# A change to a kernel

A Trainium2 kernel in raw Bass. Each change is traced through the code before it is run; then its result is given, and at the end why.

## The inputs

The reference program's inputs, by name, type and shape:

~~~text
x: float32 [4, 512, 512]
ctx_1024: float32 [4, 512, 256]
fside_BxSx2_0: float32 [4, 512, 2]
L0_attn_Wq: float32 [512, 512]
L0_attn_Wk: float32 [512, 512]
L0_attn_Wv: float32 [512, 512]
L0_attn_Wbeta: float32 [16, 512]
L0_attn_Wg1: float32 [32, 512]
L0_attn_Wg2: float32 [512, 32]
L0_attn_g_norm: float32 [512]
L0_attn_Wo: float32 [512, 512]
L0_xattn_in_proj_w: float32 [512, 256]
L0_xattn_conv_w: float32 [512, 1, 4]
L0_xattn_conv_b: float32 [512]
L0_xattn_x_proj_w: float32 [48, 512]
L0_xattn_dt_proj_w: float32 [512, 16]
L0_xattn_dt_proj_b: float32 [512]
L0_xattn_A_log: float32 [512, 16]
L0_xattn_D: float32 [512]
L0_ffn_up_weight: float32 [2048, 512]
L0_ffn_down_weight: float32 [512, 2048]
L0_ffn_up_scale: float32 [2048]
L0_ffn_down_scale: float32 [512]
L0_ffn_output_scale: float32 [1]
L1_attn_w_qkv: float32 [512, 1536]
L1_attn_b_qkv: float32 [1536]
L1_attn_pool_q: float32 [4, 512]
L1_attn_w_lm_qkv: float32 [512, 1536]
L1_attn_b_lm_qkv: float32 [1536]
L1_attn_w_lm_out: float32 [512, 512]
L1_attn_b_lm_out: float32 [512]
L1_attn_w_l2t_q: float32 [512, 512]
L1_attn_b_l2t_q: float32 [512]
L1_attn_w_l2t_out: float32 [512, 512]
L1_attn_b_l2t_out: float32 [512]
L1_attn_w_lm_kv: float32 [512, 1024]
L1_attn_b_lm_kv: float32 [1024]
L1_attn_w_out: float32 [512, 512]
L1_attn_b_out: float32 [512]
L1_attn_w_gate: float32 [512, 32]
L1_attn_b_gate: float32 [32]
L1_xattn_Wq: float32 [512, 512]
L1_xattn_Wkv: float32 [256, 1024]
L1_xattn_Wout: float32 [512, 512]
L1_xattn_bout: float32 [512]
L1_ffn_w1: float32 [1408, 512]
L1_ffn_w2: float32 [1408, 512]
L1_ffn_w3: float32 [512, 1408]
~~~

## The kernel

This version passes the check below. Parts that the changes do not touch are left out, as marked.

~~~python
from contextlib import ExitStack
import numpy as np
import concourse.bass as bass
from concourse import mybir
F32 = mybir.dt.float32
BF16 = mybir.dt.bfloat16
F32R = mybir.dt.float32r
ALU = mybir.AluOpType
ACT = mybir.ActivationFunctionType
AX = mybir.AxisListType
P = 128
B, L, D = 4, 512, 512
T = L // P
C = D // P
# ... lines 15 to 20 left out
        self.nc, self.ctx, self.stages, self.per, self.unrolled = nc, ctx, stages, per, unrolled
# ... lines 22 to 46 left out
    def at(self, name, k=None):
# ... lines 48 to 50 left out
    def on(self, name, turn, k=None):
        per = self.s.per.get(name, 1)
        return self.s[name], self.s.base(name) + turn * per + (per if k is None else k)
    def at_all(self, name):
        return self.s[name], self.s.base(name) + self.s.per.get(name, 1)
    def at_last_turn(self, name):
        return self.at(name, 0)
    def up(self, name, by=1):
        sem = self.s[name]
        self.s.risen[name] += by
        self.s.total[name] = self.s.total.get(name, 0) + by * (1 if isinstance(self.b, int) else B)
        if self.name == "pool" and by == 16:
            self.s.by_pool_dma.add(name)
        return sem, by
# ... lines 65 to 71 left out
class Ring:
    def __init__(self, stage, ps, first, count, plan, width=1):
        self.stage, self.ps, self.first, self.count, self.width = stage, ps, first, count, width
        self.index, self.by, per = {}, [], {}
        for i, (name, eng) in enumerate(plan):
            per[eng] = per.get(eng, 0) + 1
            self.index[name] = i
            self.by.append((eng, per[eng]))
        self.per = per
    def bank(self, name):
        at = self.first + self.index[name] % self.count * self.width
        return self.ps[:, at, :] if self.width == 1 else self.ps[:, at:at + self.width, :]
    def at_free(self, pe, name):
        i = self.index[name]
        if i >= self.count:
            eng, k = self.by[i - self.count]
        else:
            last = max(j for j in range(len(self.by)) if j % self.count == i)
            eng, k = self.by[last][0], 0
        return pe.at(f"{self.stage}_emptied_by_{eng}", k)
    def at_filled(self, eng, name):
        return eng.at(f"{self.stage}_filled", self.index[name] + 1)
    def at_emptied(self, eng, name):
        by, k = self.by[self.index[name]]
        return eng.at(f"{self.stage}_emptied_by_{by}", k)
    def at_all_emptied(self, pe):
        return [pe.at(f"{self.stage}_emptied_by_{eng}", k) for eng, k in self.per.items()]
    def fill(self, pe, name):
        rise = pe.up(f"{self.stage}_filled")
        assert pe.s.risen[f"{self.stage}_filled"] == self.index[name] + 1, name
        return rise
    def empty(self, eng, name):
        rise = eng.up(f"{self.stage}_emptied_by_{eng.name}")
        assert (eng.name, eng.s.risen[f"{self.stage}_emptied_by_{eng.name}"]) == self.by[self.index[name]], name
        return rise
class Arena:
    def __init__(self, tensor, start=0, place=None):
        self.t, self.at, self.place = tensor, start, place
# ... lines 110 to 129 left out
        self.at = at
# ... lines 131 to 141 left out
        ps = ring.bank(("xT", t))
# ... lines 143 to 148 left out
        ps = ring.bank((name, t))
        act.e.activation(
            dst[:, :, t * P:(t + 1) * P], ps.rearrange("p (c n) -> p c n", c=C), ACT.Copy).then_inc(*ring.empty(act, (name, t)))
def pe_project(pe, ring, name, lhsT, rhs, chunks, n=BANK, first=None):
    pe.e.wait_ge(*ring.at_free(pe, name))
    ps = ring.bank(name)
    m = lhsT(0).shape[-1]
    for k in range(chunks):
        ins = pe.e.matmul(ps[:m, :n], lhsT(k), rhs(k), start=(k == 0), stop=(k == chunks - 1))
# ... lines 158 to 162 left out
    ps = ring.bank(name)
# ... lines 164 to 168 left out
class Norm:
# ... lines 170 to 173 left out
        carve = Arena(carve.t, self.AT, carve.place)
# ... lines 175 to 178 left out
    def dve_tile(self, dve, r, t):
        dve.e.bn_stats(self.stats[:, t, :], r[:, t, :]).then_inc(*dve.up(f"{self.stage}_stats"))
# ... lines 181 to 195 left out
    def dve_scale(self, dve, r, out):
        s = self.stage
        dve.e.wait_ge(*dve.at(f"{s}_std"))
        dve.e.reciprocal(self.rstd, self.std).then_inc(*dve.up_step(s))
        dve.e.wait_ge(*dve.at_step(s))
        for t in range(T):
            dve.e.tensor_scalar(out[:, t, :], r[:, t, :], self.mv[:, t, 0:1],
                                         self.rstd[:, t:t + 1], ALU.subtract, ALU.mult).then_inc(*dve.up(f"{s}_normed"))
# ... lines 204 to 230 left out
    def sp_next(self, sp, dead, reads, b=0):
        assert dead[0] <= self.next.early_from and self.next.early_end <= dead[1], (dead, self.next.early_from, self.next.early_end)
        for at in reads:
# ... lines 234 to 246 left out
class Delta(Stage):
# ... lines 248 to 253 left out
    G, E = 4, 2
    Q, NQ = 32, 4
    PAIRS = B * 2
    N = T * 8
    STEPS = T * NQ
    def __init__(self, io, carve, ps, x_in, x_out):
        s = self
        s.io, s.x_in, s.x_out, s.ps = io, x_in, x_out, ps
        W = s.E * P
        s.wq, s.wk, s.wv, s.xT = (carve(C, D) for _ in range(4))
        s.dead = (0, carve.at)
        s.wo = carve(C, D)
# ... lines 266 to 269 left out
        s.ident, s.bm, s.gm = carve(P), carve(P), carve(s.G)
# ... lines 271 to 290 left out
        s.norm = Norm("delta", carve)
        s.ring = Ring("delta", ps, 0, 6, list(s.plan()))
# ... lines 293 to 329 left out
        for dst, src in ((s.wg2[:s.HD, :], "A_Wg2T"), (s.gn, "A_gn"), (s.bm, "c_block32"), (s.gm, "c_group32"),
                         (s.m_strict, "c_strict32"), (s.m_causal, "c_causal32"), (s.id32, "c_id32")):
            sp.e.dma_start(dst, io[src]).then_inc(*sp.up(w, 16))
        for dst, src in ((s.wq, "A_WqT"), (s.wv, "A_WvT"), (s.wo, "A_WoT")):
# ... lines 334 to 351 left out
    def pieces(self, n):
        return range(5 * (n - 1), min(5 * n, self.PIECES)) if n else range(0)
# ... lines 354 to 402 left out
    def sp_store(self, sp, b):
        s = self
        for t in range(T):
            sp.e.wait_ge(*sp.on("delta_normed", b, t + 1))
            sp.e.dma_start(s.x_out[b][t * P:(t + 1) * P], s.x[:, b % 2, t]).then_inc(*sp.up("delta_stored", 16))
# ... lines 408 to 459 left out
        s, e, R = self, pe.e, self.ring
# ... lines 461 to 469 left out
        ps = R.bank(("beta", b))
# ... lines 471 to 475 left out
    def pe_k(self, pe, n):
        s, R, cols = self, self.ring, self.columns(n)
# ... lines 478 to 487 left out
        s, e, R = self, pe.e, self.ring
# ... lines 489 to 511 left out
        s, R = self, self.ring
# ... lines 513 to 520 left out
        s, R = self, self.ring
# ... lines 522 to 525 left out
        s, e, R = self, pe.e, self.ring
# ... lines 527 to 546 left out
    def pe_fill(self, pe, n):
        s, e, R, cols = self, pe.e, self.ring, self.columns(n)
# ... lines 549 to 588 left out
        s, e, R = self, pe.e, self.ring
# ... lines 590 to 613 left out
        s, e, R = self, pe.e, self.ring
# ... lines 615 to 622 left out
        ps = R.bank(name).rearrange("p (t w) -> p t w", t=2)[:, t % 2]
# ... lines 624 to 628 left out
        for at in range(8):
# ... lines 630 to 669 left out
        s, e, R = self, act.e, self.ring
# ... lines 671 to 685 left out
        s, e, R = self, act.e, self.ring
# ... lines 687 to 696 left out
        s, e, R = self, act.e, self.ring
# ... lines 698 to 706 left out
        s, R = self, self.ring
# ... lines 708 to 714 left out
        s, e, R = self, act.e, self.ring
# ... lines 716 to 723 left out
    def act_fill(self, act, n):
        s, e, R = self, act.e, self.ring
# ... lines 726 to 730 left out
        pieces = s.pieces(n)
# ... lines 732 to 834 left out
        s, R = self, self.ring
# ... lines 836 to 838 left out
        at = lambda v, c: v.rearrange("p (t h) j -> p t h j", t=T)[:, :, c * s.G:(c + 1) * s.G, :]
# ... lines 840 to 851 left out
        s, R = self, self.ring
# ... lines 853 to 856 left out
        ps = R.bank(("V", n, h)).rearrange("p (t w) -> p t w", t=2)
        dve.e.tensor_tensor(w(s.bv[:, 2 * h:2 * h + 2]), w(ps), spread(s.beta[:, 2 * h:2 * h + 2, s.heads(n)], 3, s.HD), ALU.mult).then_inc(*R.empty(dve, ("V", n, h)))
    def dve_causal(self, dve, n, c):
        s, R = self, self.ring
# ... lines 861 to 863 left out
        ps = R.bank(("PT", n, c)).rearrange("p (t h j) -> p t h j", t=T, h=s.G)
# ... lines 865 to 867 left out
        s, e, R = self, dve.e, self.ring
# ... lines 869 to 891 left out
        s, R = self, self.ring
# ... lines 893 to 898 left out
        ps = R.bank(("o", p, h)).rearrange("p (t w) -> p t w", t=2)
# ... lines 900 to 915 left out
        s, R = self, self.ring
# ... lines 917 to 925 left out
class Scan(Stage):
# ... lines 927 to 929 left out
    N, R, K = 16, 16, 4
    CC = 2
    W = 2
    G = 8
# ... lines 934 to 945 left out
        s.io, s.x_in, s.x_out, s.ps = io, x_in, x_out, ps
        s.pad, s.early_from = s.K - 1, carve.at
        s.wi, s.ctx, s.wk = carve(s.CC, D), carve(s.CC, s.pad + L), carve(s.K, s.CC, len(s.PE_CONV) * P)
        s.up = carve(len(s.POOL_CONV), s.pad + L)
# ... lines 950 to 952 left out
        s.ident = carve(P)
# ... lines 954 to 964 left out
        s.norm = Norm("scan", carve)
# ... lines 966 to 984 left out
        for dst, src in ((s.cw, "B_conv"), (s.cb, "B_convb"), (s.dtb, "B_dtb"), (s.A, "B_Alog"), (s.Dp, "B_D")):
# ... lines 986 to 1014 left out
        sp.b = b
# ... lines 1016 to 1018 left out
    def pe_in(self, pe, b, c, half=None):
# ... lines 1020 to 1027 left out
        bank = s.ps[:, s.FRONT if b else c, :]
# ... lines 1029 to 1066 left out
        ins = e.tensor_tensor(s.dt[:, b % 2, c] if last else s.taps[:, 0], s.taps[:, 0], s.taps[:, k], ALU.add)
# ... lines 1068 to 1103 left out
        sp.b = b
        sp.e.wait_ge(*sp.at("scan_xd"))
        sp.e.dma_start(s.io["d_bc"][b].rearrange("a n l -> (a n) l"), s.xd[s.R:s.R + 2 * s.N, :]).then_inc(*sp.up("scan_bc_kept", 16))
    def sp_rows(self, sp, b, g):
        s = self
        sp.b = b
        if g == 0:
            sp.e.wait_ge(*sp.at("scan_bc_kept"))
        turn = b * s.G + g
        if turn >= s.SLOTS:
            eb, eg = divmod(turn - s.SLOTS, s.G)
            sp.b = eb
            sp.e.wait_ge(*sp.at("scan_hC", (C - 1) * s.G + eg + 1))
            sp.b = b
        src = spread(s.io["d_bc"][b][:, g * s.W:(g + 1) * s.W, :], 0, P)
        sp.e.dma_start(s.bc[:, turn % s.SLOTS], src).then_inc(*sp.up(f"scan_rows{g}", 16))
# ... lines 1120 to 1176 left out
    def dve_drive(self, dve, b, c, g):
        s = self
        dve.b = b
        i, turn = (b * C + c) * s.G + g, b * s.G + g
# ... lines 1181 to 1210 left out
    def pool_weigh(self, pool, b, c, g):
        s = self
        pool.b = b
        i, k, turn = (b * C + c) * s.G + g, c * s.G + g + 1, b * s.G + g
# ... lines 1215 to 1235 left out
        sp.b = b
# ... lines 1237 to 1262 left out
        bank = s.ps[:, s.TAIL if b < B - 1 else t, :]
# ... lines 1264 to 1284 left out
    def dve_shift(self, dve, b):
        s, norm = self, self.norm
# ... lines 1287 to 1297 left out
    def sp_store(self, sp, b):
        s = self
        sp.b = b
        for t in range(T):
            sp.e.wait_ge(*sp.at("scan_normed", k=t + 1))
            sp.e.dma_start(s.x_out[b][t * P:(t + 1) * P], s.x[:, b % 2, t]).then_inc(*sp.up("scan_stored", 16))
# ... lines 1304 to 1437 left out
class SignFFN(Stage):
# ... lines 1439 to 1448 left out
        s.io, s.x_in, s.x_out = io, x_in, x_out
        s.early_from = carve.at
        first = carve(2, C, 512, dt=F32R)
        s.us, s.ident = carve(s.FC), carve(P)
# ... lines 1453 to 1456 left out
        s.w, s.wq = carve(s.WF), carve(s.WF, dt=BF16)
# ... lines 1458 to 1460 left out
        s.up = [first[:, 0], first[:, 1], second[:, 0], second[:, 1]]
# ... lines 1462 to 1467 left out
        s.norm = Norm("sign", carve)
        s.ring = Ring("sign", ps, 0, 8, list(s.plan()))
# ... lines 1470 to 1533 left out
        s, R = self, self.ring
# ... lines 1535 to 1542 left out
        s, e, R = self, pe.e, self.ring
# ... lines 1544 to 1548 left out
        ps = R.bank(("up", b, m))
# ... lines 1550 to 1554 left out
        s, e, R = self, pe.e, self.ring
        pe.e.wait_ge(*R.at_free(pe, ("y", b, t)))
        ps = R.bank(("y", b, t))
# ... lines 1558 to 1564 left out
        s, R = self, self.ring
# ... lines 1566 to 1570 left out
        s, R = self, self.ring
# ... lines 1572 to 1588 left out
        s, e, R = self, act.e, self.ring
# ... lines 1590 to 1612 left out
        act.e.activation(s.wq, s.w, ACT.Copy, bias=-ROUND).then_inc(*act.up("sign_quantised"))
# ... lines 1614 to 1616 left out
    def dve_x(self, dve, b, t):
        s, R = self, self.ring
# ... lines 1619 to 1621 left out
        cols = slice(t * P, (t + 1) * P)
        ps = R.bank(("xT", b, t)).rearrange("p (c n) -> p c n", c=C)
# ... lines 1624 to 1626 left out
        e.tensor_tensor(low, ps, high.bitcast(F32), ALU.subtract).then_inc(*R.empty(dve, ("xT", b, t)))
    def dve_h(self, dve, b, m):
        s, R = self, self.ring
# ... lines 1630 to 1633 left out
        s, e, R = self, dve.e, self.ring
# ... lines 1635 to 1651 left out
    def dve_mean(self, dve, i):
        s, e, R = self, dve.e, self.ring
        one = slice(i, i + 1)
# ... lines 1655 to 1668 left out
        s, e, R = self, dve.e, self.ring
# ... lines 1670 to 1696 left out
class Landmark(Stage):
# ... lines 1698 to 1726 left out
        s.io, s.x_in, s.x_out = io, x_in, x_out
        s.w = carve(s.SLOTS, C, D)
        s.bv, s.blv, s.bgv, s.bo, s.bg = carve(D), carve(D), carve(D), carve(D), carve(s.H)
# ... lines 1730 to 1732 left out
        s.x, s.wg, s.ident = carve(T, D), carve(C, s.H), carve(P)
        s.bq, s.bk, s.blq, s.bl2q, s.pool, s.bm16 = carve(C), carve(C), carve(C), carve(C), carve(C, s.M), carve(s.HC)
        s.dead_from = carve.at
        s.wk, s.wq, s.cos, s.sin = carve(C, D), carve(C, D), carve(L), carve(L)
        s.early_end = carve.at
        s.xT, s.raw, s.sw, s.m1 = carve(C, L), carve(2, L), carve(2, L), carve(L)
# ... lines 1739 to 1783 left out
    def item(self, i, n=None):
# ... lines 1785 to 1881 left out
    def sp_store(self, sp, b):
        s = self
        for t in range(T):
            sp.e.wait_ge(*sp.on("landmark_normed", b, t + 1))
            sp.e.dma_start(s.x_out[b][t * P:(t + 1) * P], s.x[:, t]).then_inc(*sp.up("landmark_stored", 16))
# ... lines 1887 to 2165 left out
    def pe_global(self, pe, b, k):
        s, e, R = self, pe.e, self.ring
        i = s.item(k + 2, s.NG)
        if i is not None:
            half, t = divmod(i, T)
# ... lines 2171 to 2183 left out
        if k - 1 in (T, 2 * T):
            half = k // T - 1
# ... lines 2186 to 2269 left out
    def act_exp(self, act, b, i):
        s, j = self, b * self.N + i
        act.e.wait_ge(*s.ring.at_emptied(act, ("s", b, i)))
        if i >= 3:
            act.e.wait_ge(*s.ring.at_filled(act, ("t", b, i - 3)))
        elif b:
            act.e.wait_ge(*s.ring.at_filled(act, ("gt", b - 1, s.NG - 1)))
        act.e.activation(s.p[:, i % 3], s.sc[:, i % 2], ACT.Exp).then_inc(*act.up("landmark_p"))
# ... lines 2278 to 2292 left out
    def act_global(self, act, b, k):
        s, e, R = self, act.e, self.ring
        i = s.item(k - 1, s.NG)
        if i is not None:
            name = ("gt", b, i)
            half, t = divmod(i, T)
# ... lines 2299 to 2516 left out
    def dve_global(self, dve, b, k):
# ... lines 2518 to 2520 left out
        if i is not None:
            half, t = divmod(i, T)
# ... lines 2523 to 2532 left out
            e.scalar_tensor_tensor(gs, gs, s.EPS, s.rgate[:, b % 2, t, 16 * half:16 * half + 16], ALU.max, ALU.mult).then_inc(*dve.up_step(st))
# ... lines 2534 to 2536 left out
        if i is not None:
# ... lines 2538 to 2542 left out
            s.dve_shift(dve, sc, R.bank(name), None, s.mx[:, i % 2], 16, s.NL).then_inc(*R.empty(dve, name))
        if k - 1 in (T, 2 * T):
            for c in range(k // T * 2 - 2, k // T * 2):
                dve.e.wait_ge(*R.at_filled(dve, ("go", b, c)))
                dve.e.wait_ge(*s.ro.at_emptied(dve, ("o", b, c)))
                e.tensor_tensor(s.lT[:, c], s.lT[:, c], R.bank(("go", b, c)), ALU.add).then_inc(*R.empty(dve, ("go", b, c)))
    def dve_y(self, dve, b, t):
# ... lines 2550 to 2552 left out
        e.tensor_tensor(s.x[:, t], s.x[:, t], R.bank(("y", b, t)), ALU.add).then_inc(*R.empty(dve, ("y", b, t)))
# ... lines 2554 to 2559 left out
    def dve_scale(self, dve, b):
        dve.b = b
        self.norm.dve_scale(dve, self.x, self.x)
        dve.b = 0
    def dve_all(self, dve):
# ... lines 2565 to 2588 left out
        s.dve_scale(dve, B - 1)
class Cross(Stage):
    name, pool_works, unrolled, PLACED = "cross", True, True, True
    H, DH = 32, 16
    CC = 2
    Q_PARTS = (0, 0, 1)
    K_PARTS = (0, 1, 0)
    N = 3 * 16
    UNITS, HU = 4 * B, 8
# ... lines 2598 to 2603 stand in the diff
    EARLY = ("cross_weights", "cross_x", "cross_pos", "cross_ctx")
    RING = ("cross_filled", "cross_emptied_by_act", "cross_emptied_by_dve", "cross_max_filled", "cross_max_emptied_by_dve",
            "cross_exp_filled", "cross_exp_emptied_by_act", "cross_av_filled", "cross_av_emptied_by_act", "cross_dve_step", "cross_pool_step")
    BY_BATCH = ("cross_x", "cross_pos", "cross_ctx", "cross_sines", "cross_residual", "cross_biased", "cross_stored", "cross_normed",
                "cross_var", "cross_std", "cross_stats", "cross_aggregated")
    def __init__(self, io, carve, ps, x_in, x_out):
        s = self
        s.io, s.x_in, s.x_out, s.ps = io, x_in, x_out, ps
        s.V, s.E = carve(s.SLOTS, T, s.HU, s.VW), carve(2, s.G, L)
        carve.skip_to(Y_AT)
        s.xr, s.bo, s.oS = carve(T, D), carve(D), carve(L)
        s.early_from = carve.at
        s.wq, s.wkv, s.ident, s.freq, s.sign = carve(C, D), carve(s.CC, 2 * D), carve(P), carve(P), carve(1)
        s.x, s.ctx, s.pos = carve(T, D), carve(s.CC, L), carve(L)
        s.early_end = carve.at
# ... lines 2619 to 2625 stand in the diff
        s.parts = carve(2, 2, L, dt=F32R)
        s.mx = carve(2, T, s.HU)
# ... lines 2628 to 2639 stand in the diff
    def iterations(self):
# ... lines 2641 to 2670 stand in the diff
        s.sp_x(sp, 0)
        for dst, src in ((s.freq[:32], "c_freq"), (s.sign, "c_sign")):
            sp.e.dma_start(dst, io[src]).then_inc(*sp.up(w, 16))
        s.sp_ctx(sp, 0)
        for dst, src in ((s.wq, "E_wq"), (s.wkv, "E_wkv")):
            load_weight(sp, w, dst, io[src])
    def sp_before(self, sp):
        s, io = self, self.io
        load_weight(sp, "cross_late", s.wo, io["E_wo"])
        sp.e.dma_start(s.bo, io["E_bo"].partition_broadcast(P)).then_inc(*sp.up("cross_late", 16))
    def sp_x(self, sp, b):
        s = self
        if b:
            sp.e.wait_ge(*s.ring.at_filled(sp, ("xT", b - 1, T - 1)))
            sp.e.wait_ge(*s.ring.at_filled(sp, ("ang", b - 1)))
        sp.e.dma_start(s.x, s.x_in[b].rearrange("(t p) d -> p t d", p=P)).then_inc(*sp.up("cross_x", 16))
        sp.e.dma_start(s.pos[:32], s.io["E_posT"][b]).then_inc(*sp.up("cross_pos", 16))
    def sp_ctx(self, sp, b):
        s = self
        if b:
            sp.e.wait_ge(*s.ring.at_filled(sp, ("V", C * b - 1)))
        sp.e.dma_start(s.ctx, s.io["B_ctxT"][b].rearrange("(c p) l -> p c l", p=P)).then_inc(*sp.up("cross_ctx", 16))
    def sp_rows(self, sp, u, half):
        s = self
        sp.e.wait_ge(*s.ring.at_emptied(sp, ("mT", u, half)))
        for p in range(2):
            at = 64 * p + s.N
            sp.e.dma_start(s.Qs[at:at + 2, u % s.SLOTS, 2 * half:2 * half + 2].bitcast(F32),
                           s.mT[4 * p:4 * p + 4, half, :].bitcast(F32)).then_inc(*sp.up(f"cross_max_rows{half}", 16))
# ... lines 2700 to 2706 left out
    def sp_stack(self, sp, f, w):
# ... lines 2708 to 2713 left out
        if f >= s.SLOTS:
            sp.e.wait_ge(*s.rexp.at_filled(sp, (f - s.SLOTS, s.STEPS - 1)))
# ... lines 2716 to 2723 left out
    def sp_one_rows(self, sp):
        s = self
        sp.e.wait_ge(*sp.at_all("cross_ones"))
        for p in range(2):
            at = 64 * p + s.N
            sp.e.dma_start(s.Ks[at:at + 2].rearrange("p a h l -> p (a h) l").bitcast(F32), spread(s.one[:2], 1, s.SLOTS * s.HU // 2)).then_inc(*sp.up("cross_one_rows", 16))
    def sp_all(self, sp):
# ... lines 2731 to 2734 left out
        for f in range(s.AHEAD):
            for w in range(2):
                if f + 1 < s.AHEAD:
                    s.sp_swap(sp, f + 1, w)
                s.sp_stack(sp, f, w)
                if f + 1 == s.AHEAD and w == 0:
# ... lines 2741 to 2778 stand in the diff
    def rope(self, eng, f, w):
        s, e, R, n = self, eng.e, self.ring, "qk"[w]
        b = f // C
        eng.e.wait_ge(*eng.on("cross_sines", b))
        eng.e.wait_ge(*R.at_emptied(eng, ("ang", b)))
# ... lines 2784 to 2791 left out
        e.tensor_tensor(s.m1[:, w], s.m1[:, w], s.m2[:, w], ALU.add).then_inc(*eng.up(f"cross_rot_{n}"))
# ... lines 2793 to 2796 left out
        e.tensor_copy(hi, s.m1[:, w]).then_inc(*eng.up_step("cross"))
        eng.e.wait_ge(*eng.at_step("cross"))
        e.tensor_tensor(lo, s.m1[:, w], hi.bitcast(F32), ALU.subtract).then_inc(*eng.up(f"cross_parts_{n}"))
    def pool_all(self, pool):
# ... lines 2801 to 2875 stand in the diff
        if m == 0:
            pe.e.wait_ge(*pe.on("cross_stack_q", u))
            pe.e.wait_ge(*pe.on("cross_stack_k", u))
        pe.e.wait_ge(*s.rmax.at_free(pe, (u, m)))
        rows = slice(64 * p, 64 * p + s.N)
        pe.e.matmul(s.rmax.bank((u, m)), s.Qs[rows, slot, hh, t * P:(t + 1) * P], s.Ks[rows, slot, hh, :],
                    start=True, stop=True).then_inc(*s.rmax.fill(pe, (u, m)))
    def head(self, e):
        return e // (self.G * self.KEYS), e // self.G % self.KEYS, e % self.G
    def pe_exp(self, pe, u, i):
        s, slot = self, u % self.SLOTS
        g, k, j = s.head(i)
        if i == u == 0:
            pe.e.wait_ge(*pe.at_all("cross_ones"))
            pe.e.wait_ge(*pe.at_all("cross_one_rows"))
        if k == j == 0:
            pe.e.wait_ge(*pe.on(f"cross_max_rows{g}", u))
        pe.e.wait_ge(*s.rexp.at_free(pe, (u, i)))
        hh, p = 2 * g + j // 2, j % 2
        rows = slice(64 * p, 64 * p + s.N + 2)
        pe.e.matmul(s.rexp.bank((u, i)), s.Ks[rows, slot, hh, k * P:(k + 1) * P], s.Qs[rows, slot, hh, :],
                    start=True, stop=True).then_inc(*s.rexp.fill(pe, (u, i)))
    def pe_values(self, pe, u, g, k):
        s, e = self, pe.e
        if k == 0:
            pe.e.wait_ge(*s.rav.at_free(pe, (u, g)))
            if g == 0:
                pe.e.wait_ge(*s.ring.at_emptied(pe, ("V", u)))
        pe.e.wait_ge(*s.rexp.at_emptied(pe, (u, (g * s.KEYS + k) * s.G + s.G - 1)))
        ps = s.rav.bank((u, g))
        for j in range(s.G):
            ins = e.matmul(ps[32 * j:32 * j + 32, :], s.V[:, u % s.SLOTS, k, s.G * g + j, :], s.E[:, k % 2, j, :], start=(k == 0), stop=(k == s.KEYS - 1))
        if k < s.KEYS - 1:
            ins.then_inc(*pe.up("cross_weighed"))
        else:
            ins.then_inc(*s.rav.fill(pe, (u, g)))
# ... lines 2912 to 2934 stand in the diff
    def act_misc(self, act, name):
        s, e, R = self, act.e, self.ring
        what, u = name[0], name[1]
        if s.EMPTIES[what] != "act":
# ... lines 2939 to 2941 left out
        if what == "xT":
            if name[2] == 0 and u:
                act.e.wait_ge(*R.at_filled(act, ("Rq", C * u - 1)))
            ins = e.activation(s.xT[:, :, name[2] * P:(name[2] + 1) * P], ps.rearrange("p (c n) -> p c n", c=C), ACT.Copy)
        elif what == "ang":
# ... lines 2947 to 2951 left out
        elif what in ("Rq", "Rk"):
            w = "qk".index(what[1])
# ... lines 2954 to 2956 left out
            ins = e.activation(s.raw[:, w], ps, ACT.Copy, scale=(s.DH ** -0.5, 1.0)[w])
        elif what == "V":
            if u >= s.SLOTS:
                act.e.wait_ge(*s.rav.at_filled(act, (u - s.SLOTS, 1)))
            ins = e.activation(s.V[:, u % s.SLOTS, :, :, 0:16], ps.rearrange("p (t h d) -> p t h d", t=T, h=s.HU), ACT.Copy)
        elif what == "mT":
            if u:
# ... lines 2964 to 2972 stand in the diff
        g, k, j = s.head(i)
        if j == 0:
            before = (u * 2 + g) * s.KEYS + k - 2
            if before >= 0:
                bu, bg, bk = before // (2 * s.KEYS), before // s.KEYS % 2, before % s.KEYS
                if bk < s.KEYS - 1:
                    act.e.wait_ge(*act.on("cross_weighed", bu, bg * (s.KEYS - 1) + bk + 1))
                else:
                    act.e.wait_ge(*s.rav.at_filled(act, (bu, bg)))
        act.e.wait_ge(*s.rexp.at_filled(act, (u, i)))
        act.e.activation(s.E[:, k % 2, j], s.rexp.bank((u, i)), ACT.Exp).then_inc(*s.rexp.empty(act, (u, i)))
    def act_av(self, act, u, g):
        s = self
        act.e.wait_ge(*s.rav.at_filled(act, (u, g)))
        last = (u, 0) if g else (u - 1, 1)
        if last[0] >= 0:
            act.e.wait_ge(*s.ring.at_filled(act, ("turn",) + last))
        act.e.activation(s.oS, s.rav.bank((u, g)), ACT.Copy).then_inc(*s.rav.empty(act, (u, g)))
# ... lines 2991 to 3010 stand in the diff
    def dve_before(self, dve):
        s, e = self, dve.e
        e.memset(s.one[:2], 1.0).then_inc(*dve.up("cross_ones"))
        e.memset(s.V[:, :, :, :, 16:17], 1.0).then_inc(*dve.up("cross_ones"))
        e.memset(s.V[:, :, :, :, 17:], 0.0).then_inc(*dve.up("cross_ones"))
        dve.e.wait_ge(*dve.at_all("cross_weights"))
        s.rope(dve, 0, 1)
    def dve_misc(self, dve, name):
        s, e, R = self, dve.e, self.ring
        what, u = name[0], name[1]
        if s.EMPTIES[what] != "dve":
            return
        ps = R.bank(name)
        dve.e.wait_ge(*R.at_filled(dve, name))
        if what == "turn":
            g = name[2]
            v = ps.rearrange("p (t h n) -> p t h n", t=T, h=s.G)
            if g == 0 and u:
                dve.e.wait_ge(*R.at_filled(dve, ("aT", u - 1)))
            if g or u:
                dve.e.wait_ge(*R.at_emptied(dve, ("turn", u, 0) if g else ("turn", u - 1, 1)))
            e.reciprocal(s.rs, v[:, :, :, 16]).then_inc(*dve.up_step("cross"))
            dve.e.wait_ge(*dve.at_step("cross"))
            out = s.at[:, :, 64 * g:64 * g + 64].rearrange("p t (h d) -> p t h d", h=s.G)
# ... lines 3035 to 3044 stand in the diff
                dve.b = 0
    def dve_parts(self, dve, u, half):
        s, e, st = self, dve.e, "cross"
        if u:
            dve.e.wait_ge(*s.ring.at_filled(dve, ("mT", u - 1, half)))
        mx = s.mx[:, u % 2, :, s.G * half:s.G * (half + 1)].rearrange("q t (h p) -> q t p h", p=2)
        dve.e.wait_ge(*s.rmax.at_emptied(dve, (u, (half + 1) * s.STEPS // 2 - 1)))
        hi, lo = s.mp[:, half, :, :, 0, :], s.mp[:, half, :, :, 1, :]
        e.tensor_copy(hi, mx).then_inc(*dve.up_step(st))
        dve.e.wait_ge(*dve.at_step(st))
        e.tensor_tensor(lo, mx, hi.bitcast(F32), ALU.subtract).then_inc(*dve.up(f"cross_max_parts{half}"))
# ... lines 3056 to 3078 stand in the diff
    F = 1408
    FC = F // P
    PARTS = [(0, 512), (512, 512), (1024, 384)]
# ... lines 3082 to 3087 left out
    def __init__(self, io, carve, ps, x_in, x_out):
# ... lines 3089 to 3107 left out
    def steps(self):
# ... lines 3109 to 3124 left out
    def sp_early(self, sp):
        s, io, w = self, self.io, "ternary_weights"
        s.sp_x(sp, 0)
        sp.e.dma_start(s.ident, io["c_masks"][:, 0, :]).then_inc(*sp.up(w, 16))
# ... lines 3129 to 3133 left out
    def sp_x(self, sp, b):
        sp.e.dma_start(self.x[:, b % 3], self.x_in[b].rearrange("(t p) d -> p t d", p=P)).then_inc(*sp.up(f"ternary_x{b}", 16))
    def sp_all(self, sp):
        s = self
        for b in range(B):
            for t in range(T):
                sp.e.wait_ge(*sp.on("ternary_normed", b, t + 1))
                sp.e.dma_start(s.x_out[b][t * P:(t + 1) * P], s.x[:, b % 3, t]).then_inc(*sp.up("ternary_stored", 16))
# ... lines 3142 to 3250 left out
    def dve_hidden(self, dve, i):
# ... lines 3252 to 3263 left out
        one = slice(i % 4, i % 4 + 1)
# ... lines 3265 to 3303 left out
    def dve_scale(self, dve, b):
        x = self.x[:, b % 3]
        dve.b = b
        self.norm.dve_scale(dve, x, x)
        dve.b = 0
STAGES = [Delta, Scan, SignFFN, Landmark, Cross, Ternary]
def build(nc, io, per):
    with ExitStack() as ctx:
# ... lines 3312 to 3331 left out
        def _(e):
# ... lines 3333 to 3343 left out
        def _(e):
# ... lines 3345 to 3354 left out
        def _(e):
# ... lines 3356 to 3365 left out
        def _(e):
# ... lines 3367 to 3376 left out
        def _(e):
# ... lines 3378 to 3479 left out
~~~

## The check

Each version is built for the chip and then run in the instruction-level simulator with its race detector on. The run must end, and the outputs must be finite and agree with the reference within bounds. A version can fail by a data race, a semaphore race, a deadlock, NaN or inf, wrong values, a read of memory that it has not written, or a refusal by the build. The simulator fills memory that was never written with NaN and refuses most reads of bytes that still belong to an earlier tile. The race detector takes semaphore waits and drains, with what follows from them, as order. Queue order serves between TensorE's matmuls and transposes, except in the row-tile case below; on another engine it does not order a compute instruction's write after an earlier compute instruction's read, whatever the distance. It also counts as data races, when nothing orders them, two engines on one PSUM bank and 32-partition quadrant, reads included; two matmuls from different row tiles of one tiling mode into one bank and quadrant; and two Pool instructions in which different Q7 cores both read or both write the same 16 partitions, the cores being counted from each operand's start partition. A wait on an engine's compute instruction covers its earlier compute instructions. Most reads of SBUF or PSUM bytes last written under another tensor's name are refused, padding included.

## Change 1, to the kernel above

~~~diff
--- before.py
+++ after.py
@@ -2598,6 +2598,8 @@
     G = 4
     KEYS = L // P
     STEPS = HU * T
+    PAIRS = STEPS // 2
+    RESIDUAL_AT = (4, 8, 12, 13)
     SLOTS, AHEAD = 4, 3
     VW = 32
     ONCE = ("cross_weights", "cross_late", "cross_ones", "cross_one_rows", "cross_half_pi")
@@ -2619,7 +2621,7 @@
         s.rows_from = carve.at
         s.Qs, s.Ks = carve(s.SLOTS, s.HU // 2, L, dt=F32R), carve(s.SLOTS, s.HU // 2, L, dt=F32R)
         s.rows_to = carve.at
-        s.one = carve(L)
+        s.one = s.E[:2, 0, 0]
         s.wo, s.half_pi, s.xT = carve(C, D), carve(1), carve(C, L)
         s.cos, s.sin = carve(2, L), carve(2, L)
         s.raw, s.m1, s.m2 = carve(2, L), carve(2, L), carve(2, L)
@@ -2628,12 +2630,13 @@
         s.mp = carve(2, T, 2, 2, 2, dt=F32R)
         s.mT = carve(2, L, dt=F32R)
         s.rs = carve(T, s.G)
-        s.at, s.aT = carve(T, P), carve(C, L)
+        s.at, s.aT = carve(T, P), carve(2, C, L)
         s.norm = Norm("cross", carve)
-        s.ring = Ring("cross", ps, 7, 1, [(name, s.EMPTIES[name[0]]) for i in s.iterations() for _, name in s.misc(i)])
         s.rexp = Ring("cross_exp", ps, 0, 3, [((u, e), "act") for u in range(s.UNITS) for e in range(s.STEPS)])
         s.rmax = Ring("cross_max", ps, 3, 3, [((u, m), "dve") for u in range(s.UNITS) for m in range(s.STEPS)])
         s.rav = Ring("cross_av", ps, 6, 1, [((u, g), "act") for u in range(s.UNITS) for g in range(2)])
+        s.misc = [item for i in s.iterations() for item in s.small(i)]
+        s.ring = Ring("cross", ps, 7, 1, [(name, s.EMPTIES[name[0]]) for name, _ in s.misc])
     EMPTIES = {"xT": "act", "ang": "act", "Rq": "act", "Rk": "act", "V": "act", "mT": "act", "turn": "dve", "aT": "act", "y": "dve"}
     def turns(self, name):
         return 1 if name in self.ONCE + self.RING else B if name in self.BY_BATCH else self.UNITS
@@ -2641,30 +2644,44 @@
         return range(-self.AHEAD - 1, self.UNITS + 1)
     def unit(self, u):
         return u if 0 <= u < self.UNITS else None
-    def misc(self, i):
-        s = self
-        f, nb = i + s.AHEAD, (i + s.AHEAD + 1) // C
+    def small(self, i):
+        s = self
+        f, nb, b = i + s.AHEAD, (i + s.AHEAD + 1) // C, i // C - 1
         starts = (i + s.AHEAD + 1) % C == 0 and nb < B
         items = []
+        if s.unit(i) is not None:
+            items.append((("mT", i, 1), [1]))
+        if s.unit(i - 1) is not None:
+            items.append((("turn", i - 1, 1), [2]))
         if s.unit(f) is not None and i != -1:
-            items += [(1, ("Rq", f)), (7, ("Rk", f))]
+            items.append((("Rq", f), [3, 3, 5, 5]))
+        if s.unit(i - 1) is not None:
+            items.append((("aT", i - 1), [6]))
+        if s.unit(f) is not None and i != -1:
+            items.append((("Rk", f), [7, 7]))
+        if s.unit(i + 1) is not None:
+            items.append((("mT", i + 1, 0), [8]))
+        if s.unit(f) is not None:
+            items.append((("V", f), [9, 9]))
         if s.unit(i) is not None:
-            items += [(3, ("mT", i, 1)), (21, ("turn", i, 0))]
-        if s.unit(i - 1) is not None:
-            items += [(5, ("turn", i - 1, 1)), (13 if i > C and i % C == 1 else 11, ("aT", i - 1))]
-        if s.unit(f) is not None:
-            items.append((15, ("V", f)))
-        if s.unit(i + 1) is not None:
-            items.append((19, ("mT", i + 1, 0)))
+            items.append((("turn", i, 0), [10]))
         if i == -2:
-            items += [(25, ("Rq", f + 1)), (27, ("Rk", f + 1))]
+            items += [(("Rq", f + 1), [11, 11, 13, 13]), (("Rk", f + 1), [15, 15])]
         if starts:
-            items.append((17, ("ang", nb)))
-            items += [(at, ("xT", nb, t)) for t, at in enumerate((9, 13, 23, 25))]
-        ends = range(T) if i == s.UNITS else (0, 1) if i > 0 and i % C == 0 else (2, 3) if i > C and i % C == 1 else ()
-        at = (13, 15, 17, 19) if i == s.UNITS else (27, 29, 9, 11)
-        items += [(at[t], ("y", i // C - 1, t)) for t in ends]
-        return sorted(items)
+            items += [(("ang", nb), [11])] + [(("xT", nb, t), [12 + t]) for t in range(T)]
+        if i == s.UNITS:
+            items += [(("y", b, t), [7 + 2 * t] * C) for t in range(T)]
+        elif b >= 0 and i % C:
+            items.append((("y", b, (0, 0, 2, 3)[i % C]), [11, 11, 13, 13]))
+            if i % C == 1:
+                items.append((("y", b, 1), [14, 15, 15, 16]))
+        return [(name, [s.PAIRS * i + at for at in steps]) for name, steps in items]
+    def pieces(self, step):
+        return [(name, k, len(steps)) for name, steps in self.misc for k, at in enumerate(steps) if at == step]
+    def ended(self, step):
+        return [name for name, steps in self.misc if steps[-1] == step]
+    def res(self, b):
+        return (self.xr, self.x)[b % 2]
     def sp_early(self, sp):
         s, io, w = self, self.io, "cross_weights"
         sp.e.dma_start(s.ident, io["c_masks"][:, 0, :]).then_inc(*sp.up(w, 16))
@@ -2741,38 +2758,40 @@
                     s.sp_rows(sp, 0, 0)
         for i in range(s.UNITS + 1):
             f, nb = i + s.AHEAD, i // C + 1
-            if i >= 0 and i % C == 0 and nb < B:
+            if i % C == 0 and nb < B:
                 s.sp_x(sp, nb)
+            if s.unit(i) is not None:
+                s.sp_rows(sp, i, 1)
+            if i % C == 0 and i >= 2 * C:
+                s.sp_store(sp, i // C - 2)
             if s.unit(f) is not None:
                 s.sp_swap(sp, f, 0)
-            if s.unit(i) is not None:
-                s.sp_rows(sp, i, 1)
-            if s.unit(f) is not None:
                 s.sp_swap(sp, f, 1)
-            if i % C == 1 and i > C:
-                s.sp_store(sp, i // C - 1)
-            if s.unit(f) is not None:
                 s.sp_stack(sp, f, 0)
             if s.unit(i + 1) is not None:
                 s.sp_rows(sp, i + 1, 0)
             if s.unit(f) is not None:
                 s.sp_stack(sp, f, 1)
-            if i >= 0 and i % C == 0 and nb < B:
+            if i % C == 0 and nb < B:
                 s.sp_ctx(sp, nb)
-            if i > 0 and i % C == 2:
-                s.sp_residual(sp, i // C)
+            if i in s.RESIDUAL_AT:
+                s.sp_residual(sp, s.RESIDUAL_AT.index(i))
         s.sp_next(sp, (s.rows_from, s.rows_to), [s.rexp.at_filled(sp, (s.UNITS - 1, s.STEPS - 1))], B - 2)
         s.sp_store(sp, B - 1)
     def sp_residual(self, sp, b):
         s = self
+        if b >= 2:
+            sp.e.wait_ge(*sp.on("cross_stored", b - 2))
+        else:
+            sp.e.wait_ge(*s.ring.at_filled(sp, ("xT", B - 1, T - 1) if b else ("xT", 0, T - 1)))
         if b:
-            sp.e.wait_ge(*sp.on("cross_stored", b - 1))
-        sp.e.dma_start(s.xr, s.x_in[b].rearrange("(t p) d -> p t d", p=P)).then_inc(*sp.up("cross_residual", 16))
+            sp.e.wait_ge(*sp.on("cross_biased", b - 1))
+        sp.e.dma_start(s.res(b), s.x_in[b].rearrange("(t p) d -> p t d", p=P)).then_inc(*sp.up("cross_residual", 16))
     def sp_store(self, sp, b):
         s = self
         for t in range(T):
             sp.e.wait_ge(*sp.on("cross_normed", b, t + 1))
-            sp.e.dma_start(s.x_out[b][t * P:(t + 1) * P], s.xr[:, t]).then_inc(*sp.up("cross_stored", 16))
+            sp.e.dma_start(s.x_out[b][t * P:(t + 1) * P], s.res(b)[:, t]).then_inc(*sp.up("cross_stored", 16))
     def pool_before(self, pool):
         s = self
         pool.e.memset(s.half_pi, float(np.pi / 2)).then_inc(*pool.up("cross_half_pi"))
@@ -2801,75 +2820,77 @@
         s = self
         for i in s.iterations():
             f = i + s.AHEAD
+            if i - 1 in s.RESIDUAL_AT:
+                s.pool_bias(pool, s.RESIDUAL_AT.index(i - 1))
             if s.unit(f) is not None:
                 s.rope(pool, f, 0)
                 if f:
                     s.rope(pool, f, 1)
-            if i > 0 and i % C == 3:
-                b = i // C
-                if b == 0:
-                    pool.e.wait_ge(*pool.at_all("cross_late"))
-                pool.e.wait_ge(*pool.on("cross_residual", b))
-                for t in range(T):
-                    pool.e.tensor_tensor(s.xr[:, t], s.xr[:, t], s.bo, ALU.add).then_inc(*pool.up("cross_biased"))
+    def pool_bias(self, pool, b):
+        s = self
+        if b == 0:
+            pool.e.wait_ge(*pool.at_all("cross_late"))
+        pool.e.wait_ge(*pool.on("cross_residual", b))
+        for t in range(T):
+            pool.e.tensor_tensor(s.res(b)[:, t], s.res(b)[:, t], s.bo, ALU.add).then_inc(*pool.up("cross_biased"))
     def pe_before(self, pe):
         pe.e.wait_ge(*pe.at_all("cross_weights"))
-    def pe_misc(self, pe, name):
+    def pe_misc(self, pe, name, piece, pieces):
         s, e, R = self, pe.e, self.ring
         what, u = name[0], name[1]
         ps = R.bank(name)
+        if piece == 0:
+            s.pe_misc_ready(pe, name)
+            pe.e.wait_ge(*R.at_free(pe, name))
         if what == "xT":
-            b, t = u, name[2]
-            if t == 0:
-                pe.e.wait_ge(*pe.on("cross_x", b))
-            pe.e.wait_ge(*R.at_free(pe, name))
+            t = name[2]
             for c in range(C):
                 ins = e.transpose(ps[:, c * P:(c + 1) * P], s.x[:, t, c * P:(c + 1) * P], s.ident)
         elif what == "ang":
-            pe.e.wait_ge(*pe.on("cross_pos", u))
-            pe.e.wait_ge(*R.at_free(pe, name))
             ins = e.matmul(ps, s.freq[:32], s.pos[:32], start=True, stop=True)
         elif what in ("Rq", "Rk"):
-            b, cols = u // C, slice(u % C * P, (u % C + 1) * P)
-            if what == "Rq":
-                pe.e.wait_ge(*R.at_emptied(pe, ("xT", b, T - 1)))
-            else:
-                pe.e.wait_ge(*pe.on("cross_ctx", b))
-            pe.e.wait_ge(*R.at_free(pe, name))
-            wt, src, n = (s.wq, s.xT, C) if what == "Rq" else (s.wkv, s.ctx, s.CC)
-            for k in range(n):
-                ins = e.matmul(ps, wt[:, k, cols], src[:, k, :], start=(k == 0), stop=(k == n - 1))
+            cols = slice(u % C * P, (u % C + 1) * P)
+            wt, src = (s.wq, s.xT) if what == "Rq" else (s.wkv, s.ctx)
+            ins = e.matmul(ps, wt[:, piece, cols], src[:, piece, :], start=(piece == 0), stop=(piece == pieces - 1))
         elif what == "V":
             cols = slice(D + u % C * P, D + (u % C + 1) * P)
-            pe.e.wait_ge(*R.at_free(pe, name))
-            for t in range(T):
+            for t in (2 * piece, 2 * piece + 1):
                 for k in range(s.CC):
                     ins = e.matmul(ps[:, t * P:(t + 1) * P], s.ctx[:, k, t * P:(t + 1) * P], s.wkv[:, k, cols], start=(k == 0), stop=(k == s.CC - 1))
         elif what == "mT":
-            half = name[2]
-            pe.e.wait_ge(*pe.on(f"cross_max_parts{half}", u))
-            pe.e.wait_ge(*R.at_free(pe, name))
             for t in range(T):
-                ins = e.transpose(ps[:2 * s.G, t * P:(t + 1) * P], s.mp[:, half, t].rearrange("q p a h -> q (p a h)").bitcast(F32), s.ident)
+                ins = e.transpose(ps[:2 * s.G, t * P:(t + 1) * P], s.mp[:, name[2], t].rearrange("q p a h -> q (p a h)").bitcast(F32), s.ident)
         elif what == "turn":
-            pe.e.wait_ge(*s.rav.at_emptied(pe, (u, name[2])))
-            pe.e.wait_ge(*R.at_free(pe, name))
             for t in range(T):
                 ins = e.transpose(ps[:, t * P:(t + 1) * P], s.oS[:, t * P:(t + 1) * P], s.ident)
         elif what == "aT":
-            pe.e.wait_ge(*R.at_emptied(pe, ("turn", u, 1)))
-            pe.e.wait_ge(*R.at_free(pe, name))
             for t in range(T):
                 ins = e.transpose(ps[:, t * P:(t + 1) * P], s.at[:, t, :], s.ident)
         else:
-            b, t = u, name[2]
-            if t == 0:
-                pe.e.wait_ge(*pe.at_all("cross_late"))
-                pe.e.wait_ge(*R.at_emptied(pe, ("aT", C * b + C - 1)))
-            pe.e.wait_ge(*R.at_free(pe, name))
-            for k in range(C):
-                ins = e.matmul(ps, s.aT[:, k, t * P:(t + 1) * P], s.wo[:, k, :], start=(k == 0), stop=(k == C - 1))
-        ins.then_inc(*R.fill(pe, name))
+            t = name[2]
+            ins = e.matmul(ps, s.aT[:, u % 2, piece, t * P:(t + 1) * P], s.wo[:, piece, :], start=(piece == 0), stop=(piece == pieces - 1))
+        if piece == pieces - 1:
+            ins.then_inc(*R.fill(pe, name))
+    def pe_misc_ready(self, pe, name):
+        s, R = self, self.ring
+        what, u = name[0], name[1]
+        if what == "xT" and name[2] == 0:
+            pe.e.wait_ge(*pe.on("cross_x", u))
+        elif what == "ang":
+            pe.e.wait_ge(*pe.on("cross_pos", u))
+        elif what == "Rq":
+            pe.e.wait_ge(*R.at_emptied(pe, ("xT", u // C, T - 1)))
+        elif what == "Rk":
+            pe.e.wait_ge(*pe.on("cross_ctx", u // C))
+        elif what == "mT":
+            pe.e.wait_ge(*pe.on(f"cross_max_parts{name[2]}", u))
+        elif what == "turn":
+            pe.e.wait_ge(*s.rav.at_emptied(pe, (u, name[2])))
+        elif what == "aT":
+            pe.e.wait_ge(*R.at_emptied(pe, ("turn", u, 1)))
+        elif what == "y" and name[2] == 0:
+            pe.e.wait_ge(*pe.at_all("cross_late"))
+            pe.e.wait_ge(*R.at_emptied(pe, ("aT", C * u + C - 1)))
     def pe_max(self, pe, u, m):
         s, slot = self, u % self.SLOTS
         hh, t, p = m // (2 * T), m // 2 % T, m % 2
@@ -2912,23 +2933,22 @@
     def pe_all(self, pe):
         s = self
         for i in s.iterations():
-            misc = dict(s.misc(i))
-            for m in range(1, s.STEPS, 2):
+            for step in range(s.PAIRS):
+                tiles = (2 * step, 2 * step + 1)
                 if s.unit(i) is not None:
-                    s.pe_exp(pe, i, m - 1)
-                    s.pe_exp(pe, i, m)
+                    for e in tiles:
+                        s.pe_exp(pe, i, e)
                 if s.unit(i + 1) is not None:
-                    s.pe_max(pe, i + 1, m - 1)
-                    s.pe_max(pe, i + 1, m)
-                if m % s.G == 1:
-                    g, k, _ = s.head((m - 5) % s.STEPS)
-                    if m == 1 and s.unit(i - 1) is not None:
+                    for m in tiles:
+                        s.pe_max(pe, i + 1, m)
+                if step % 2 == 0:
+                    g, k, _ = s.head((2 * step - 4) % s.STEPS)
+                    if step == 0 and s.unit(i - 1) is not None:
                         s.pe_values(pe, i - 1, g, k)
-                    if m > 1 and s.unit(i) is not None:
+                    if step and s.unit(i) is not None:
                         s.pe_values(pe, i, g, k)
-                for at in (m - 1, m):
-                    if at in misc:
-                        s.pe_misc(pe, misc[at])
+                for piece in s.pieces(s.PAIRS * i + step):
+                    s.pe_misc(pe, *piece)
     def act_before(self, act):
         act.e.wait_ge(*act.at_all("cross_weights"))
         act.e.wait_ge(*act.at_all("cross_half_pi"))
@@ -2964,9 +2984,9 @@
                 act.e.wait_ge(*act.on(f"cross_max_rows{name[2]}", u - 1))
             ins = e.activation(s.mT[:2 * s.G, name[2]], ps[:2 * s.G, :], ACT.Copy)
         else:
-            if u % C == 0 and u:
-                act.e.wait_ge(*R.at_filled(act, ("y", u // C - 1, T - 1)))
-            ins = e.activation(s.aT[:, u % C, :], ps, ACT.Copy)
+            if u % C == 0 and u >= 2 * C:
+                act.e.wait_ge(*R.at_filled(act, ("y", u // C - 2, T - 1)))
+            ins = e.activation(s.aT[:, u // C % 2, u % C, :], ps, ACT.Copy)
         ins.then_inc(*R.empty(act, name))
     def act_exp(self, act, u, i):
         s = self
@@ -2991,20 +3011,20 @@
     def act_all(self, act):
         s = self
         for i in s.iterations():
-            misc = dict(s.misc(i))
-            for m in range(s.STEPS):
+            for step in range(s.PAIRS):
                 if s.unit(i) is not None:
-                    s.act_exp(act, i, m)
-                if m == 2 and s.unit(i - 1) is not None:
+                    s.act_exp(act, i, 2 * step)
+                    s.act_exp(act, i, 2 * step + 1)
+                if step == 1 and s.unit(i - 1) is not None:
                     s.act_av(act, i - 1, 1)
-                if m == 18 and s.unit(i) is not None:
+                if step == 9 and s.unit(i) is not None:
                     s.act_av(act, i, 0)
-                if m == 18 and i % C == 1 and i > C:
-                    act.b = i // C - 1
+                if step == 0 and i % C == 0 and i >= 2 * C:
+                    act.b = i // C - 2
                     s.norm.act_sqrt(act)
                     act.b = 0
-                if m - 1 in misc:
-                    s.act_misc(act, misc[m - 1])
+                for name in s.ended(s.PAIRS * i + step):
+                    s.act_misc(act, name)
         act.b = B - 1
         s.norm.act_sqrt(act)
         act.b = 0
@@ -3035,10 +3055,11 @@
             e.tensor_tensor(out, v[:, :, :, 0:16], spread(s.rs, 3, 16), ALU.mult).then_inc(*R.empty(dve, name))
         else:
             t = name[2]
+            x = s.res(u)
             dve.e.wait_ge(*dve.on("cross_biased", u, t + 1))
-            e.tensor_tensor(s.xr[:, t], s.xr[:, t], ps, ALU.add).then_inc(*R.empty(dve, name))
+            e.tensor_tensor(x[:, t], x[:, t], ps, ALU.add).then_inc(*R.empty(dve, name))
             dve.e.wait_ge(*R.at_emptied(dve, name))
-            s.norm.dve_tile(dve, s.xr, t)
+            s.norm.dve_tile(dve, x, t)
             if t == T - 1:
                 dve.b = u
                 s.norm.dve_moments(dve)
@@ -3056,23 +3077,23 @@
     def dve_all(self, dve):
         s = self
         for i in s.iterations():
-            misc = dict(s.misc(i))
-            for m in range(s.STEPS):
-                if s.unit(i + 1) is not None:
-                    u = i + 1
-                    h, t = m // (2 * T) * 2 + m % 2, m // 2 % T
-                    dve.e.wait_ge(*s.rmax.at_filled(dve, (u, m)))
-                    dve.e.tensor_reduce(s.mx[:, u % 2, t, h:h + 1], s.rmax.bank((u, m)), AX.X, ALU.max, negate=True).then_inc(*s.rmax.empty(dve, (u, m)))
-                    if m % (s.STEPS // 2) == s.STEPS // 2 - 1:
-                        s.dve_parts(dve, u, m // (s.STEPS // 2))
-                if m == 20 and i % C == 1 and i > C:
-                    dve.b = i // C - 1
-                    s.norm.dve_scale(dve, s.xr, s.xr)
-                    dve.b = 0
-                if m - 2 in misc:
-                    s.dve_misc(dve, misc[m - 2])
-        dve.b = B - 1
-        s.norm.dve_scale(dve, s.xr, s.xr)
+            for step in range(s.PAIRS):
+                u = s.unit(i + 1)
+                if u is not None:
+                    for p in range(2):
+                        m, h, t = 2 * step + p, step // T * 2 + p, step % T
+                        dve.e.wait_ge(*s.rmax.at_filled(dve, (u, m)))
+                        dve.e.tensor_reduce(s.mx[:, u % 2, t, h:h + 1], s.rmax.bank((u, m)), AX.X, ALU.max, negate=True).then_inc(*s.rmax.empty(dve, (u, m)))
+                    if step % (s.PAIRS // 2) == s.PAIRS // 2 - 1:
+                        s.dve_parts(dve, u, step // (s.PAIRS // 2))
+                if step == 1 and i % C == 0 and i >= 2 * C:
+                    s.dve_scale(dve, i // C - 2)
+                for name in s.ended(s.PAIRS * i + step):
+                    s.dve_misc(dve, name)
+        s.dve_scale(dve, B - 1)
+    def dve_scale(self, dve, b):
+        dve.b = b
+        self.norm.dve_scale(dve, self.res(b), self.res(b))
         dve.b = 0
 class Ternary(Stage):
     name, unrolled = "ternary", True
~~~

### Trace

1. The hunks in order.
   - New constants `PAIRS = STEPS // 2` (16) and `RESIDUAL_AT = (4, 8, 12, 13)`.
   - `s.one` becomes a view of `s.E`. `s.aT` becomes two slots, and `misc` becomes a list with piece steps.
   - `small`, `pieces`, `ended` and `res` are new. `res(b)` alternates `s.xr` and `s.x`.
   - `sp_all` moves `sp_rows`, `sp_store` and `sp_residual`. `sp_residual` gets new waits on `cross_stored`, `xT` and `cross_biased`.
   - `pool_bias` moves to the iteration after a residual load.
   - `pe_misc` is cut into pieces on PSUM bank 7. `pe_all`, `act_all` and `dve_all` step by pairs.
   - The `aT` write in ACT waits two batches back. The norm calls move to `i = 8, 12, 16` and the end.

2. Does `s.one = s.E[:2, 0, 0]` collide with the exponentials? `dve_before` memsets it to 1.0, and `sp_one_rows` waits for all of `cross_ones` before its DMAs read it. The first writer of `E[:, 0, 0]` is `act_exp(0, 0)`, which waits for `rexp` filled. `pe_exp` at `i == u == 0` first waits `at_all("cross_one_rows")`. The DMA reads have therefore landed first, and the shape is still `[2, 512]`. Closed.

3. Does the one-bank ring keep its order? `fill` asserts index order and piece 0 waits for the previous item to be emptied, so items must not interleave.
   - An ordinary `i` has steps 1, 2, 3-5, 6, 7, 8, 9, 10.
   - At `i = -2` the extra `Rq` takes 11-13 and `Rk` takes 15.
   - At `i = -4, 0, 4, 8`, `ang` takes 11 and `xT` 12 to 15. `y` is absent there because it needs `i % C` nonzero.
   - At `i = 5`, `y(0,0)` takes 11-13 and `y(0,1)` takes `[14, 15, 15, 16]`. Step 16 is step 0 of `i = 6`, whose first item is at step 1.
   - At `i = 16`, `aT(15)` is at 6 and `y(3, t)` at 7, 9, 11, 13.
   
   No two items overlap. Each item has bank 7 to itself, and the accumulations cut across pieces (`Rq`, `Rk`, `y`) have `start` on piece 0 only. Closed.

4. Does any engine wait for ever? ACT empties an item ended at step s after `act_exp` of tiles 2s and 2s+1, which PE filled before its pieces of step s.
   - `pe_values` at step 8 takes `head(12)`, g 0, k 3, which fills `rav`. ACT takes it at step 9, and `turn(i, 0)` follows at step 10.
   - At step 0, `head(28)` is g 1, k 3 of unit i-1. ACT takes it at step 1, and `turn(i-1, 1)` is at step 2.
   - SP at `i` waits for `mT(i,1)` (step 1), then `Rq` (5), `Rk` (7) and `mT(i+1,0)` (8), in rising order.
   - `sp_store(0)` at `i = 8` needs `dve_scale(0)` at step 1, which follows `y(0,3)` at `i = 7` step 13.
   - The pool at `i = 9` waits for residual 1, issued at the end of SP's `i = 8` after `xT(3,3)` at step 15.
   
   No cycle appears.

5. Is `aT` overwritten too soon? `y(0, t)` reads slot 0 at `i = 5` to 7, while `aT(4)` to `aT(6)` go to slot 1. `aT(8)` at `i = 9` waits for `y(0, 3)` filled. PE's wait on `aT(C * u + C - 1)` emptied covers the four chunks before `y`. Closed.

6. Is `s.x` free when residual 1 loads into it? `sp_residual(1)` waits for `xT(3, 3)` filled, the last transpose reading `s.x`. PE itself had waited for `cross_x` of batch 3, so the earlier DMA write has landed. Norm buffers follow in order: `dve_scale(0)` at `i = 8` comes before the first tile of batch 1 at `i = 9`. The DVE wait on `R.at_emptied(dve, name)` before `dve_tile` covers that earlier DVE work. Closed.

7. Who can satisfy the new residual waits? `sp_residual` has `sp.e.wait_ge(*sp.on("cross_stored", b - 2))` for `b >= 2`. One batch store is four DMAs of 16, so one turn is 64 and `on("cross_stored", 0)` means base + 64.
   - SP at `i = 8`: `sp_store(sp, 0)`, bringing the promised total to 64. Later, `sp_residual(1)` waits on `xT` and `cross_biased`, not on `cross_stored`.
   - SP at `i = 12`: `if i % C == 0 and i >= 2 * C` issues `sp_store(sp, 1)`, four more DMAs, promised total 128.
   - Later in the same `i = 12`: `sp_residual(2)` waits for base + 64.
   
   Is store 0 already known complete before store 1 is issued? `sp_store` waits only on `cross_normed`, an instruction of DVE. Nothing printed between `i = 8` and `i = 12` waits on `cross_stored`, and the compute chain does not consume an output store. So, going by waits on `cross_stored` alone, both groups may be in flight.

8. Could queue order rescue the count? The Trainium skill's DMA page says completion is not FIFO per issuing engine. It also says that when two DMAs in flight share one semaphore, a wait for the earlier count can be met by the later DMA's early engine increments. If both groups were in flight, base + 64 could mix increments of store 0 with those of store 1. The wait would then not prove that store 0 has finished reading `s.xr`, and the following DMA overwrites `s.xr` with batch 2's residual.

9. How did the removed order differ? It issued store `b-1` at `i % C == 1` and waited for `cross_stored` of `b-1` one iteration later. With store 0 at `i = 5` and residual 1 at `i = 6`, the wait equalled everything issued, so only the full set could meet it. In the new order residual 3 at `i = 13` waits for base + 128 with 128 issued, which is also exact. Only residual 2 waits for a partial total.

10. The other moved semaphores. `cross_residual`: load `b` waits for `cross_biased` of `b - 1`, and the pool bias had waited for load `b - 1`, so one load is in flight at a time. The `cross_max_rows` DMAs of successive units stay separated by PE and ACT progress. On space, `one` frees 2 KiB and `aT` adds 8 KiB; the total cannot be formed from the printed lines.

11. Weighing. Schedule, ring order and new buffers close. The one remaining fault is residual 2's wait at base + 64 after eight store DMAs have been issued. It is structural: every schedule issues store 1 before that wait, whatever the actual timing. An overwrite of `s.xr` during store 0's read would be its consequence. The forecast is a semaphore race on `cross_stored`.

Verdict before the run: it fails with a semaphore race (chance of passing: 14 in 100).

### Result

The version passed the check. It also gave the right result on a Trainium2 chip.

## Why change 1 passed

A near version failed with a semaphore race:

~~~text
SemaphoreRace: SP (I-1574) increments semaphore 154:signal22 from 116 to 132 and is not ordered after Pool (I-3918)'s wait for it >= 116, which can be met by SP (I-1566) (incremented it to 116) and also by this update: on hardware the wait may pass after either.
~~~

From that version to this one:

~~~diff
--- before.py
+++ after.py
@@ -2785,4 +2785,6 @@
         else:
             sp.e.wait_ge(*s.ring.at_filled(sp, ("xT", B - 1, T - 1) if b else ("xT", 0, T - 1)))
+        if b:
+            sp.e.wait_ge(*sp.on("cross_biased", b - 1))
         sp.e.dma_start(s.res(b), s.x_in[b].rearrange("(t p) d -> p t d", p=P)).then_inc(*sp.up("cross_residual", 16))
     def sp_store(self, sp, b):
~~~

The semaphore to follow is `cross_residual`. Each load adds 16 to it, and Pool waits for load `b` with `pool.on("cross_residual", b)`. `RESIDUAL_AT = (4, 8, 12, 13)` puts the last two loads one iteration apart.

In this version load 3 first meets `sp.e.wait_ge(*sp.on("cross_biased", b - 1))`. Pool raises `cross_biased` for batch 2 only after its wait for load 2, so no later increment can meet that wait.

The near version differs only by that wait. In its message SP I-1574 raises a semaphore from 116 to 132, unordered with Pool I-3918's wait for 116. The message gives no batch numbers, but its two SP instructions are eight apart, and of successive loads only 2 and 3 are that close: three instructions for each of two `sp_rows`, the wait on `cross_stored`, and the load. Earlier loads have other order: by `i = 12` SP's `sp_stack`, whose waits are not printed, presumably depends on Pool's `rope` after `pool_bias` of batch 1. At `i = 13`, `f` is 16, so there is no stack, while `pool_bias` of batch 2 has only begun that iteration. The wait on `cross_stored` for batch 1 does not depend on it.

The old kernel waited for the store of batch `b - 1`, which follows its bias. The deciding rule, that a wait must not be satisfiable by an uncounted increment ordered after neither the wait nor the increments it counts, is behind the message; the Trainium skill's DMA page gives the same hazard for two DMAs in flight on one semaphore.

The trace in hindsight. Steps 7 and 8 describe the partial count at the wait `sp.on("cross_stored", b - 2)`, and step 11 forecast a failure from it. The count is right: at `i = 12` SP has issued 128, and load 2 waits for base + 64. What was assumed is that the checker reports this. The run reported nothing there. The message concerns an SP increment unordered with another engine's wait; here SP issues both stores before its own wait, so store 1's increments are not ordered after that wait, but they are safe if they are ordered after store 0's.

The skill page's caution about two DMAs sharing a semaphore still applies in principle, and a pass does not refute it. Store 0 is issued four iterations earlier, before load 1, and the `cross_normed` waits of store 1 come after Pool's wait for load 1. The passing version still has this partial-count wait.

Step 10 closed `cross_residual` correctly, citing `cross_biased`. Its argument covers every load; it did not single out loads 2 and 3 at `i = 12` and `i = 13`, where that line is essential. Step 11 called the fault structural and forecast a semaphore race, leaving 14 in 100 for a pass, which outran the evidence.

To carry over. When a change brings two DMA loads on one semaphore closer together, check that the later load waits for a signal raised after the consumer's wait for the earlier one, or for the earlier load itself. Before forecasting a checker failure from a partial-count wait, check whether the uncounted increments are ordered after the wait or after the increments it counted.
